# Transformer layers: attention, quantised feed-forward and mixture-of-experts on normalised tokens

A Trainium2 kernel in raw Bass, and a series of changes to it. Each change is traced through the code, then its result is given.

The kernel runs a sequence of phases (attention in a low-rank and a full form, a block-quantised feed-forward, and a routed expert layer) over 16 batches of 256 tokens held in `k.X`. In attention, each engine calls `walk`, which goes through the same `ORDER` list; an entry with stage s works on batch t - s at step t, so several batches are in flight, with a prologue, a `Fori` of three passes of three steps, and an epilogue. PSUM banks 2 to 7 form three pairs that the names in `BUFFERED` take in rotation, and `self.before` holds the semaphore count that frees the pair being taken. Queries and keys are split into bf16 pieces in `qs` and `ks`, transposed into `qT` and `kT` (three slots each), scored once as `nat` to get the row maximum and once as `s` for the exponentials. Named semaphores with counts proportional to the batch index order the engines, and a `Chain` semaphore orders dependent instructions on one engine.

## The inputs

The reference program's inputs, by name, type and shape:

~~~text
L0_attn_x: float32 [16, 256, 128]
L0_attn_Wqa: float32 [128, 64]
L0_attn_Wqb: float32 [64, 128]
L0_attn_Wkva: float32 [128, 32]
L0_attn_Wkvb: float32 [32, 64]
L0_attn_Wout: float32 [128, 128]
L0_attn_bout: float32 [128]
L0_ffn_w_gate: float32 [352, 128]
L0_ffn_w_up: float32 [352, 128]
L0_ffn_w_down: float32 [128, 352]
L1_attn_Wqkv: float32 [128, 384]
L1_attn_bqkv: float32 [384]
L1_attn_Wout: float32 [128, 128]
L1_attn_bout: float32 [128]
L1_ffn_router_w: float32 [8, 128]
L1_ffn_w_gate: float32 [8, 128, 512]
L1_ffn_w_up: float32 [8, 128, 512]
L1_ffn_w_down: float32 [8, 512, 128]
~~~

## The kernel

This version passes the check below. Parts that the changes do not touch are left out, as marked.

~~~python
from contextlib import ExitStack
import numpy as np
import concourse.bass as bass
from concourse import mybir
F32 = mybir.dt.float32
BF16 = mybir.dt.bfloat16
I32 = mybir.dt.int32
ALU = mybir.AluOpType
ACT = mybir.ActivationFunctionType
AX = mybir.AxisListType
P = 128
D = 128
B, S = 16, 256
NT = B * S // P
EPS = 1e-5
I0 = 352
BLK = 16
NBX, NBH = D // BLK, I0 // BLK
HC = [(0, 128), (128, 128), (256, 96)]
EXPO, HALF = 0x7F800000, 0x00400000
MAGIC = 1.5 * 2.0 ** 22
NUDGE = 1.0 - 2.0 ** -22
H, DH = 16, 8
SL = 64
QL, KVL = 64, 32
NEG = -1e30
NE, FF = 8, 512
FC = FF // P
GT = 4
NG = NT // GT
DR = D + 1
RING = 4
NS = 72
TABLES = P + 2 * P + 3 * 384
assert NS % RING == 0 and NS >= (2 * NT * P + NE * (P - 1)) // P
CR = 2
ROUND = 1.5 * 2.0 ** 23
def ds(start, n):
    return slice(start, start + n) if isinstance(start, int) else bass.ds(start, n)
class Chain:
    def __init__(self, eng, sem):
        self.eng, self.sem, self.base, self.n = eng, sem, 0, 0
    def did(self, ins):
        ins.then_inc(self.sem, 1)
        self.n += 1
    def settle(self):
        self.wait_ge(self.sem, self.base + self.n)
    def wait_ge(self, sem, value):
        self.eng.wait_ge(sem, value)
    def run(self, ins):
        self.did(ins)
        self.settle()
    def enter(self, i, per_pass):
        self.start = self.base + self.n
        self.base, self.n, self.per_pass = self.start + i * per_pass, 0, per_pass
    def leave(self, passes):
        assert self.n == self.per_pass, (self.n, self.per_pass)
        self.base, self.n = self.start + passes * self.per_pass, 0
def quantise(nc, ch, src, t, cols, free=None, read=None):
    c = slice(*cols)
    b = slice(cols[0] // BLK, cols[1] // BLK)
# ... lines 62 to 90 left out
QD = 6
def dequantise(nc, out, t, cols, minus, done):
    c = slice(*cols)
    b = slice(cols[0] // BLK, cols[1] // BLK)
    nb = (cols[1] - cols[0]) // BLK
    q = t["mg"][:, c]
    nc.gpsimd.tensor_tensor(q, t["xn"][:, c], t["mg"][:, c], ALU.subtract).then_inc(minus[0], 1)
    nc.gpsimd.wait_ge(*minus)
    nc.gpsimd.tensor_tensor(out[:, c].rearrange("p (n k) -> p n k", k=BLK), q.rearrange("p (n k) -> p n k", k=BLK),
                            t["scale"][:, b].unsqueeze(2).broadcast_to([P, nb, BLK]), ALU.mult).then_inc(done, 1)
class Stats:
    def __init__(self, k):
        self.k = k
        self.var = k.sem("variances_ready")
        self.std = k.sem("square_roots_ready")
        self.ready = k.sem("statistics_ready")
    def vector(self, eng, ch, phase):
# ... lines 108 to 114 left out
        ch.run(v.tensor_tensor(k.nt[:, :], k.nt[:, :], k.nt[:, :], ALU.mult))
        v.scalar_tensor_tensor(k.veps[:, :], k.nt[:, :], 0.25, k.veps[:, :], ALU.mult, ALU.add).then_inc(self.var, 1)
        eng.wait_ge(self.std, phase + 1)
        ch.run(v.reciprocal(k.rstd[:, :], k.std[:, :]))
# ... lines 119 to 123 left out
    def scalar(self, eng, phase):
        k = self.k
        eng.wait_ge(self.var, phase + 1)
        k.nc.scalar.activation(k.std[:, :], k.veps[:, :], ACT.Sqrt).then_inc(self.std, 1)
def bn_stats(k, tile):
    return k.nc.vector.bn_stats(k.bn[:, ds(tile, 1), :], k.X[:, ds(tile, 1), :])
def normalise(k, tile, out):
    return k.nc.vector.tensor_scalar(out, k.X[:, ds(tile, 1), :], k.mean[:, ds(tile, 1)],
                                     k.rstd[:, ds(tile, 1)], ALU.subtract, ALU.mult)
class Ffn:
    N = NT // 2
    XC, HC_, ALL = (0, 2 * D), (2 * D, 2 * D + 2 * I0), (0, 2 * D + 2 * I0)
# ... lines 136 to 167 left out
    def cols(self, x, h):
        return self.ALL if x and h else self.XC if x else self.HC_
    def vector(self, eng, ch):
        k, v = self.k, self.k.nc.vector
        x0, q0 = self.x0, self.q0
        def fn(z, x, h, back):
            if h:
                eng.wait_ge(self.s_silu, x0 + z - 1)
                v.tensor_tensor(k.xh[:, 2 * D:].rearrange("p (a b) -> p a b", a=2), k.sg[:, :, :],
                                k.PS[:, 2:4, 0:I0], ALU.mult).then_inc(self.s_h, 1)
                eng.wait_ge(self.s_h, x0 + z - 1)
            if x:
                eng.wait_ge(self.s_xn, x0 + z + 1)
            free = (self.s_scaled, q0 + z) if not isinstance(z, int) or z or self.run else None
            quantise(k.nc, ch, k.xh, k.qt, self.cols(x, h), free,
                     (self.s_xn_read, x0 + z + 1) if x else None).then_inc(self.s_rounded, 1)
            if back:
                self.add(eng, z - 3)
        self.rounds(eng, fn, ch, QD)
        self.add(eng, self.N - 1)
    def add(self, eng, i):
        k, v = self.k, self.k.nc.vector
        eng.wait_ge(self.s_y_ps, self.x0 + i + 1)
        v.scalar_tensor_tensor(k.X[:, ds(2 * i, 2), :], k.PS[:, 7, 0:256].rearrange("p (a b) -> p a b", a=2),
                               0.5, k.X[:, ds(2 * i, 2), :], ALU.mult, ALU.add).then_inc(self.s_added, 1)
        eng.wait_ge(self.s_added, self.x0 + i + 1)
        for j in range(2):
            bn_stats(k, 2 * i + j)
    def gpsimd(self, eng, ch):
        k = self.k
        x0, q0 = self.x0, self.q0
        def fn(z, x, h, back):
            eng.wait_ge(self.s_rounded, q0 + z + 1)
            if x and (not isinstance(z, int) or z or self.run):
                eng.wait_ge(self.s_xqT_ps, x0 + z)
            if back or (h and self.run):
                eng.wait_ge(self.s_hqT_ps, x0 + z - 2)
            dequantise(k.nc, k.xhq, k.qt, self.cols(x, h), (self.s_minus, q0 + z + 1), self.s_scaled)
        self.rounds(eng, fn)
    def tensor(self, eng):
        k, t = self.k, self.k.nc.tensor
        x0, q0 = self.x0, self.q0
        def fn(z, x, h, back):
            eng.wait_ge(self.s_scaled, q0 + z + 1)
            if x:
                for j in range(2):
                    last = t.transpose(k.PS[:, 4, j * P:(j + 1) * P], k.xhq[:, j * D:(j + 1) * D], k.ident[:, :])
                last.then_inc(self.s_xqT_ps, 1)
            if h:
                for j in range(2):
                    for c, (o, w) in enumerate(HC):
                        o += 2 * D + j * I0
                        last = t.transpose(k.PS[0:w, 5 + j, c * P:(c + 1) * P], k.xhq[:, o:o + w], k.ident[:, :])
                last.then_inc(self.s_hqT_ps, 1)
            if x:
                eng.wait_ge(self.s_xqT, x0 + z + 1)
                if not isinstance(z, int) or z or self.run:
                    eng.wait_ge(self.s_h, x0 + z)
                for j in range(2):
                    for w, bank in ((0, 0), (1, 2)):
                        last = t.matmul(k.PS[:, bank + j, 0:I0], k.xqT[:, j * P:(j + 1) * P], k.wguT[:, w, :],
                                        start=True, stop=True)
                last.then_inc(self.s_gu_ps, 1)
            if h:
                eng.wait_ge(self.s_hqT, x0 + z - 1)
                if back:
                    eng.wait_ge(self.s_added, x0 + z - 2)
                for j in range(2):
                    for c, (o, w) in enumerate(HC):
                        last = t.matmul(k.PS[:, 7, j * D:(j + 1) * D], k.hqT[0:w, j, c, :], k.wdT[0:w, c, :],
                                        start=c == 0, stop=c == 2)
                last.then_inc(self.s_y_ps, 1)
        self.rounds(eng, fn)
    def scalar(self, eng):
        k, s = self.k, self.k.nc.scalar
        x0, n = self.x0, self.N
        def normalised(i):
            for j in range(2):
                ins = s.activation(k.xh[:, j * D:(j + 1) * D], k.X[:, ds(2 * i + j, 1), :].squeeze(1), ACT.Identity,
                                   bias=k.nmr[:, ds(2 * i + j, 1)], scale=k.rstd[:, ds(2 * i + j, 1)])
            ins.then_inc(self.s_xn, 1)
        eng.wait_ge(self.k.sem("statistics_ready"), self.phase + 1)
        normalised(0)
        def fn(z, x, h, back):
            if x:
                if not (isinstance(z, int) and z == n - 1):
                    eng.wait_ge(self.s_xn_read, x0 + z + 1)
                    normalised(z + 1)
                eng.wait_ge(self.s_xqT_ps, x0 + z + 1)
                if not isinstance(z, int) or z or self.run:
                    eng.wait_ge(self.s_gu_ps, x0 + z)
                s.activation(k.xqT[:, :], k.PS[:, 4, 0:256], ACT.Copy).then_inc(self.s_xqT, 1)
            if h:
                eng.wait_ge(self.s_hqT_ps, x0 + z - 1)
                if back:
                    eng.wait_ge(self.s_y_ps, x0 + z - 2)
                s.activation(k.hqT[:, :, 0:2, :].rearrange("p a b c -> p a (b c)"), k.PS[:, 5:7, 0:256], ACT.Copy)
                s.activation(k.hqT[0:96, :, 2, :], k.PS[0:96, 5:7, 256:384], ACT.Copy).then_inc(self.s_hqT, 1)
            if x:
                eng.wait_ge(self.s_gu_ps, x0 + z + 1)
                if not isinstance(z, int) or z or self.run:
                    eng.wait_ge(self.s_h, x0 + z)
                s.activation(k.sg[:, :, :], k.PS[:, 0:2, 0:I0], ACT.Silu).then_inc(self.s_silu, 1)
        self.rounds(eng, fn)
class Attention:
    def __init__(self, k, run, low_rank):
        self.k, self.low, self.run = k, low_rank, run
        self.b0 = run * B
        name = "attn"
        self.KH = 8 if low_rank else H
        self.KP = self.KH * SL // P
        self.GV = 4 if low_rank else H
        self.W = D + (self.KH + self.GV) * DH
        self.NK0 = P if low_rank else S
        self.scale = DH ** -0.5 if low_rank else float(np.float32(1.0 / np.sqrt(D)))
        self.s_xn = k.sem(name + "_xn")
        self.s_xnT_ps = k.sem(name + "_xnT_ps")
        self.s_xnT = k.sem(name + "_xnT")
        self.s_low_ps = k.sem(name + "_low_ps")
        self.s_low = k.sem(name + "_low")
        self.s_proj_ps = k.sem(name + "_proj_ps")
        self.s_r = k.sem(name + "_r")
        self.s_v = k.sem(name + "_v")
        self.s_rope = k.sem(name + "_rope")
        self.s_split_q = k.sem(name + "_split_q")
        self.s_split_k = k.sem(name + "_split_k")
        self.s_kT = k.sem(f"attn_kT{run}")
        self.s_qT = k.sem(f"attn_qT{run}")
        self.s_go = k.sem("attn_go")
        self.s_nat_ps = k.sem(name + "_nat_ps")
        self.s_nat_read = k.sem(name + "_nat_read")
        self.s_m = k.sem(name + "_m")
        self.s_mT_ps = k.sem(name + "_mT_ps")
        self.s_mrow = k.sem(name + "_mrow")
        self.s_mput = k.sem(f"attn_mput{run}")
        self.s_s_ps = k.sem(name + "_s_ps")
        self.s_p = k.sem(name + "_p")
        self.s_pv = k.sem(name + "_pv")
        self.s_heads = k.sem(name + "_heads")
        self.s_back_ps = k.sem(name + "_back_ps")
        self.s_o = k.sem(name + "_o")
        self.s_oT_ps = k.sem(name + "_oT_ps")
        self.s_oT = k.sem(name + "_oT")
        self.s_y_ps = k.sem(name + "_y_ps")
        self.s_added = k.sem(name + "_added")
        self.s_zero = k.sem(name + "_zero")
        self.s_pool = k.sem(name + "_pool")
        self.before, self.bank, self.cleared = None, 2, None
    ORDER = [(4, "s", 5), (1, "xT"), (2, "nat", 0), (4, "s", 6), (3, "mT"), (4, "pv", 2), (1, "low"),
             (2, "nat", 1), (4, "s", 7), (1, "proj"), (2, "nat", 2), (4, "pv", 3), (4, "evac", 1), (3, "s", 0),
             (2, "nat", 3), (1, "rope"), (4, "back"), (4, "norm"), (3, "s", 1), (2, "nat", 4), (1, "split", 0),
             (3, "s", 2), (3, "pv", 0), (2, "nat", 5), (1, "split", 1), (3, "s", 3), (1, "stk", 0), (2, "nat", 6),
             (0, "x"), (4, "oT"), (3, "s", 4), (3, "pv", 1), (3, "evac", 0), (1, "stk", 1), (2, "nat", 7), (4, "y"),
             (2, "max"), (4, "add")]
    BUFFERED = ("xT", "proj", "s", "nat", "back")
    SMALL = ("low", "mT", "oT", "y")
    STEPS, FIRST, PASSES = B + 4, 7, 3
    def read(self, name, a, b):
        return {"s": (self.s_p, 8 * b + a + 1), "nat": (self.s_nat_read, 8 * b + a + 1),
                "back": (self.s_o, b + 1), "xT": (self.s_xnT, b + 1),
                "proj": (self.s_r, b + 1), "low": (self.s_low, b + 1), "mT": (self.s_mrow, b + 1),
                "oT": (self.s_oT, b + 1), "y": (self.s_added, b + 1)}[name]
    def users(self, t, names):
        for stage, name, *arg in self.ORDER:
            if name in names and (name != "low" or self.low):
                if not isinstance(t, int) or 0 <= t - stage - self.b0 < B:
                    yield name, arg[0] if arg else 0, t - stage
    def walk(self, eng, fn, ch=None, per=0):
        turn = 0
        def step(t, phase):
            nonlocal turn
            pairs, small = ([u for d in (2, 1) for u in self.users(t - d, names)] for names in (self.BUFFERED, self.SMALL))
            for stage, name, *arg in self.ORDER:
                b, a = t - stage, arg[0] if arg else 0
                if isinstance(t, int) and not 0 <= b - self.b0 < B:
                    continue
                self.before = self.cleared = None
                if name in self.BUFFERED:
                    self.bank = 2 + 2 * (turn % 3)
                    if len(pairs) >= 3:
                        self.before = self.read(*pairs[-3])
                    if name == "back":
                        self.back = self.bank
                    pairs.append((name, a, b))
                    turn += 1
                elif name in self.SMALL and (name != "low" or self.low):
                    if small:
                        self.cleared = self.read(*small[-1])
                    small.append((name, a, b))
                fn(name, a, b, (phase - stage) % 3)
        for t in range(self.FIRST):
            step(self.b0 + t, t)
        with eng.Fori(0, self.PASSES) as j:
            if ch:
                ch.enter(j, 3 * per)
            for i in range(3):
                step(3 * j + (self.b0 + self.FIRST + i), self.FIRST + i)
            if ch:
                ch.leave(self.PASSES)
        for t in range(self.FIRST + 3 * self.PASSES, self.STEPS):
            step(self.b0 + t, t)
    @staticmethod
    def later(b, n=1):
        return not isinstance(b, int) or b >= n
    def nat_cols(self):
        return [(S, P), (0, S)] if self.low else [(0, S), (S, S)]
    def s_cols(self):
        return [(P, 0, S), (0, P, P)] if self.low else [(0, 0, S), (S, 0, S)]
# ... lines 376 to 384 left out
    def masked(self, t, transposed):
        k = self.k
        for e, (cols, table) in enumerate(self.masks(transposed)):
            for u in range(2):
                rows = slice(SL * u, SL * u + SL)
                last = t.matmul(cols(k.PS[:, self.bank + u, :]), k.eye2[rows, e, :], table[rows], start=False,
                                stop=e == 1, skip_group_check=True)
        return last
    def tensor(self, eng):
        k, t = self.k, self.k.nc.tensor
        KP = self.KP
        eng.wait_ge(self.s_zero, 4 * self.run + 4)
        eng.wait_ge(self.s_pool, self.run + 1)
        def fn(name, a, b, p):
# ... lines 399 to 402 left out
            if name == "xT":
                eng.wait_ge(self.s_xn, b + 1)
                for j in range(2):
                    last = t.transpose(k.PS[:, self.bank, j * P:(j + 1) * P], k.xn[:, j, :], k.ident[:, :])
                last.then_inc(self.s_xnT_ps, 1)
            elif name == "low" and self.low:
                eng.wait_ge(self.s_xnT, b + 1)
                t.matmul(k.PS[0:QL + KVL, 1, 0:S], k.wa[:, :], k.xnT[:, :], start=True,
                         stop=True).then_inc(self.s_low_ps, 1)
            elif name == "proj":
                if self.low:
                    eng.wait_ge(self.s_low, b + 1)
                else:
                    eng.wait_ge(self.s_xnT, b + 1)
                for j in range(2):
                    tok = slice(j * P, (j + 1) * P)
                    if self.low:
                        t.matmul(k.PS[:, self.bank + j, 0:D], k.low[0:QL, tok], k.wb[0:QL, 0:D], start=True, stop=True)
                        last = t.matmul(k.PS[:, self.bank + j, D:D + 96], k.low[QL:QL + KVL, tok],
                                        k.wb[QL:QL + KVL, D:D + 96], start=True, stop=True)
                    else:
                        t.matmul(k.PS[:, self.bank + j, 0:3 * D], k.xnT[:, tok], k.wqkv[:, :], start=True, stop=False)
                        last = t.matmul(k.PS[:, self.bank + j, 0:3 * D], k.onesb[:, :], k.bias[:, 0:3 * D],
                                        start=False, stop=True)
                last.then_inc(self.s_proj_ps, 1)
            elif name == "nat":
                if a == 0:
                    eng.wait_ge(self.s_kT, 32 * (b - self.b0 + 1))
                    eng.wait_ge(self.s_qT, 32 * (b - self.b0 + 1))
                for j, (c, n) in enumerate(self.nat_cols()):
                    for u in range(2):
                        rows = slice(SL * u, SL * u + SL)
                        kg = (2 * a + u) // 4 if self.low else a
                        t.matmul(k.PS[:, self.bank + u, c:c + n], k.qT[p][rows, a, j * P:(j + 1) * P],
                                 k.kT[p][rows, kg, 0:n], start=j == 0, stop=False, skip_group_check=True)
                self.masked(t, False).then_inc(self.s_nat_ps, 1)
            elif name == "mT":
                eng.wait_ge(self.s_m, b + 1)
                bank = k.PS[0:32, 1, :].bitcast(BF16)
                for j in range(2):
                    last = t.transpose(bank[:, j * P:(j + 1) * P], k.mh[:, j, :], k.identb[:, :])
                last.then_inc(self.s_mT_ps, 1)
            elif name == "s":
                if a == 0:
                    eng.wait_ge(self.s_mput, 64 * (b - self.b0 + 1))
                for j, (c, q0, n) in enumerate(self.s_cols()):
                    for u in range(2):
                        rows = slice(SL * u, SL * u + SL)
                        kg = (2 * a + u) // 4 if self.low else a
                        t.matmul(k.PS[:, self.bank + u, c:c + n], k.kT[p][rows, kg, j * P:(j + 1) * P],
                                 k.qT[p][rows, a, q0:q0 + n], start=j == 0, stop=False, skip_group_check=True)
                self.masked(t, True).then_inc(self.s_s_ps, 1)
            elif name == "pv":
                eng.wait_ge(self.s_p, 8 * b + 2 * a + 2)
                if a == 0:
                    eng.wait_ge(self.s_v, b + 1)
                    if self.later(b):
                        eng.wait_ge(self.s_heads, 2 * b)
# ... lines 461 to 477 left out
            elif name == "oT":
                eng.wait_ge(self.s_o, b + 1)
                for j in range(2):
                    last = t.transpose(k.PS[:, 1, j * P:(j + 1) * P], k.o[:, j, :], k.ident[:, :])
# ... lines 482 to 491 left out
    def scalar(self, eng):
        k, s = self.k, self.k.nc.scalar
        def fn(name, a, b, p):
            if name == "xT":
                eng.wait_ge(self.s_xnT_ps, b + 1)
                if self.later(b):
                    eng.wait_ge(self.s_low_ps if self.low else self.s_proj_ps, b)
                s.activation(k.xnT[:, :], k.PS[:, self.bank, 0:S], ACT.Copy).then_inc(self.s_xnT, 1)
            elif name == "low" and self.low:
                eng.wait_ge(self.s_low_ps, b + 1)
                if self.later(b):
                    eng.wait_ge(self.s_proj_ps, b)
                s.activation(k.low[:, :], k.PS[0:QL + KVL, 1, 0:S], ACT.Copy).then_inc(self.s_low, 1)
            elif name == "proj":
                eng.wait_ge(self.s_proj_ps, b + 1)
                if self.later(b):
                    eng.wait_ge(self.s_split_q, b)
                    eng.wait_ge(self.s_split_k, b)
                    eng.wait_ge(self.s_v, b)
                s.activation(k.r0[:, :, 0:self.W], k.PS[:, self.bank:self.bank + 2, 0:self.W],
                             ACT.Copy).then_inc(self.s_r, 1)
            elif name == "mT":
                eng.wait_ge(self.s_mT_ps, b + 1)
                if self.later(b, self.b0 + 1):
                    eng.wait_ge(self.s_mput, 64 * (b - self.b0))
                s.activation(k.mrow[:, :], k.PS[0:32, 1, 0:P].bitcast(BF16), ACT.Copy).then_inc(self.s_mrow, 1)
            elif name == "s":
                eng.wait_ge(self.s_s_ps, 8 * b + a + 1)
                if a % 2 == 0 and (a >= 4 or self.later(b)):
                    eng.wait_ge(self.s_pv, 4 * b + a // 2 - 1)
                w = S + self.NK0
                s.activation(k.pt[:, a % 4, :, 0:w], k.PS[:, self.bank:self.bank + 2, 0:w], ACT.Exp,
                             scale=self.scale).then_inc(self.s_p, 1)
            elif name == "evac":
                eng.wait_ge(self.s_pv, 4 * b + 2 * a + 2)
                if a == 0 and self.later(b):
                    eng.wait_ge(self.s_back_ps, b)
                s.activation(k.heads[:, 2 * a:2 * a + 2, :], k.PS[:, 0, :].rearrange("p (g t) -> p g t", g=2),
                             ACT.Copy).then_inc(self.s_heads, 1)
            elif name == "oT":
                eng.wait_ge(self.s_oT_ps, b + 1)
                if self.later(b):
                    eng.wait_ge(self.s_y_ps, b)
                s.activation(k.oT[:, :], k.PS[:, 1, 0:S], ACT.Copy).then_inc(self.s_oT, 1)
        self.walk(eng, fn)
    def vector(self, eng, ch):
        k, v = self.k, self.k.nc.vector
        low, n = self.low, H + self.KH
        v.memset(k.qs[:, :, :].bitcast(F32), 0.0).then_inc(self.s_zero, 1)
        v.memset(k.vt[:, :, :, :], 0.0).then_inc(self.s_zero, 1)
        v.memset(k.v[2], 0.0).then_inc(self.s_zero, 1)
        eng.wait_ge(self.s_zero, 4 * self.run + 3)
        ch.did(v.memset(k.vt[:, :, :, DH:DH + 1], 1.0))
        v.memset(k.v[2][:, :, :, DH:DH + 1], 1.0).then_inc(self.s_zero, 1)
        qs = k.qs[:, :, :].rearrange("p a (h s d) -> p (a h) s d", s=8, d=DH)
        dq = k.dq[:, :, :, :].rearrange("p a h c -> p (a h) c")
# ... lines 548 to 550 left out
        def fn(name, a, b, p):
            if name == "x":
                if self.later(b):
                    eng.wait_ge(self.s_xnT_ps, b)
                for j in range(2):
                    last = normalise(k, 2 * (b - self.b0) + j, k.xn[:, j, :])
                last.then_inc(self.s_xn, 1)
            elif name == "rope" and low:
                eng.wait_ge(self.s_r, b + 1)
                if self.later(b):
                    eng.wait_ge(self.s_split_k, b)
                for j in range(2):
                    cs = k.cos[:, j, :].unsqueeze(1).broadcast_to([P, n, DH])
                    sn = k.sin[:, j, :].unsqueeze(1).broadcast_to([P, n, DH])
                    ch.did(v.tensor_tensor(k.rc[:, j, :, :], r0[:, j], cs, ALU.mult))
                    ch.did(v.tensor_tensor(k.rs[:, j, :, :], r0[:, j], sn, ALU.mult))
                ch.settle()
                rc, rs, rr = (x.rearrange("p a h c -> p (a h) c") for x in (k.rc[:, :, :, :], k.rs[:, :, :, :], r1))
                ch.did(v.tensor_tensor(rr[:, :, 0::2], rc[:, :, 0::2], rs[:, :, 1::2], ALU.subtract))
                v.tensor_tensor(rr[:, :, 1::2], rc[:, :, 1::2], rs[:, :, 0::2], ALU.add).then_inc(self.s_rope, 1)
            elif name == "split" and a == 0:
                if low:
                    ch.settle()
                    eng.wait_ge(self.s_rope, b + 1)
                else:
                    eng.wait_ge(self.s_r, b + 1)
                if self.later(b, self.b0 + 1):
                    eng.wait_ge(self.s_qT, 32 * (b - self.b0))
                for j in range(2):
                    ch.did(v.tensor_copy(qs[:, j * H:(j + 1) * H, 0:3, :],
                                         r[:, j, 0:H, :].unsqueeze(2).broadcast_to([P, H, 3, DH])))
                ch.settle()
                for j in range(2):
                    ch.did(v.tensor_tensor(k.dq[:, j], r[:, j, 0:H, :], qs[:, j * H:(j + 1) * H, 0, :], ALU.subtract))
                ch.settle()
            elif name == "split":
                ch.run(v.tensor_copy(qs[:, :, 3:6:2, :], dq.unsqueeze(2).broadcast_to([P, 2 * H, 2, DH])))
                v.tensor_tensor(qs[:, :, 4, :], dq, qs[:, :, 3, :], ALU.subtract).then_inc(self.s_split_q, 1)
            elif name == "nat":
                if a == 0 and self.later(b):
                    eng.wait_ge(self.s_m, b)
                eng.wait_ge(self.s_nat_ps, 8 * b + a + 1)
                two = k.PS[:, self.bank:self.bank + 2, :]
                if low:
                    out = k.m3.rearrange("p (u a) c -> p u a c", u=2)[:, :, a, :]
                    src = two[:, :, 0:3 * P].rearrange("p u (c x) -> p u c x", x=P)
                else:
                    out = k.m[:, :, :].rearrange("p j (u a) -> p u j a", u=2)[:, :, :, a]
                    src = two.rearrange("p u (j x) -> p u j x", j=2)
                v.tensor_reduce(out, src, AX.X, ALU.max).then_inc(self.s_nat_read, 1)
            elif name == "max":
                eng.wait_ge(self.s_nat_read, 8 * b + 8)
                if low:
                    ch.did(v.tensor_copy(k.m[:, 0, :], k.m3[:, :, 2]))
                    ch.run(v.tensor_tensor(k.m[:, 1, :], k.m3[:, :, 0], k.m3[:, :, 1], ALU.max))
                if self.later(b):
                    eng.wait_ge(self.s_mT_ps, b)
                m = k.m[:, :, :].rearrange("p j (u a) -> p (j u) a", u=2)
                mh = k.mh.rearrange("p j (u i a) -> p (j u) i a", u=2, i=2)
                ch.run(v.tensor_scalar(mh[:, :, 0, :], m, -1.0, None, ALU.mult))
                v.scalar_tensor_tensor(mh[:, :, 1, :], m, -1.0, mh[:, :, 0, :], ALU.mult,
                                       ALU.subtract).then_inc(self.s_m, 1)
            elif name == "norm":
                eng.wait_ge(self.s_back_ps, b + 1)
                if self.later(b):
                    eng.wait_ge(self.s_oT_ps, b)
                o = k.PS[:, self.back:self.back + 2, :].rearrange("p a (h c) -> p (a h) c", c=32)
                ch.run(v.reciprocal(k.den[:, :], o[:, :, 8]))
                v.tensor_tensor(k.o[:, :, :].rearrange("p a (h c) -> p (a h) c", c=DH), o[:, :, 0:DH],
                                k.den[:, :].unsqueeze(2).broadcast_to([P, 2 * H, DH]), ALU.mult).then_inc(self.s_o, 1)
            elif name == "add":
                eng.wait_ge(self.s_y_ps, b + 1)
                v.tensor_tensor(k.X[:, ds(2 * (b - self.b0), 2), :], k.X[:, ds(2 * (b - self.b0), 2), :],
                                k.PS[:, 1, 0:S].rearrange("p (a c) -> p a c", a=2), ALU.add).then_inc(self.s_added, 1)
                eng.wait_ge(self.s_added, b + 1)
                for j in range(2):
                    bn_stats(k, 2 * (b - self.b0) + j)
        self.walk(eng, fn, ch, (5 + 2 if low else 0) + 4 + 1 + 1 + 1)
    def gpsimd(self, eng, ch):
        k, g = self.k, self.k.nc.gpsimd
        KH, GV = self.KH, self.GV
        ch.run(g.memset(k.ks[:, :, :].bitcast(F32), 0.0))
        ks = k.ks[:, :, 0:KH * SL].rearrange("p a (h s d) -> p a h s d", s=8, d=DH)
        for j in range(2):
            ins = g.memset(ks[:, j, :, 6, 0:2], 1.0)
            if j == 0:
                ch.did(ins)
            else:
                ins.then_inc(self.s_pool, 1)
        ch.run(g.memset(k.gone[:, :], 1.0))
        eng.wait_ge(self.s_pool, self.run + 1)
        eng.wait_ge(self.s_zero, 4 * self.run + 4)
        def copy(out, x):
            return g.tensor_tensor(out, x, k.gone[:, :].unsqueeze(2).unsqueeze(3).broadcast_to(list(x.shape)), ALU.mult)
        dk = k.dk[:, 0:2 * KH * DH].rearrange("p (a h c) -> p a h c", a=2, c=DH)
        rv = k.r0[:, :, D + KH * DH:D + (KH + GV) * DH].rearrange("p a (g c) -> p a g c", c=DH)
        if self.low:
            rk = k.r1[:, :].rearrange("p (a h c) -> p a h c", a=2, c=DH)[:, :, H:H + KH, :]
        else:
            rk = k.r0[:, :, D:2 * D].rearrange("p a (h c) -> p a h c", c=DH)
        def fn(name, a, b, p):
            if name == "split" and a == 0:
                if self.low:
                    eng.wait_ge(self.s_rope, b + 1)
                else:
                    eng.wait_ge(self.s_r, b + 1)
                if self.later(b, self.b0 + 1):
                    eng.wait_ge(self.s_kT, 32 * (b - self.b0))
                for j in range(2):
                    ch.did(copy(ks[:, j, :, 2:5, :], rk[:, j].unsqueeze(2).broadcast_to([P, KH, 3, DH])))
                ch.settle()
                ch.run(g.tensor_tensor(dk, rk, ks[:, :, :, 2, :], ALU.subtract))
                for j in range(2):
                    ch.did(copy(ks[:, j, :, 0:6:5, :], dk[:, j].unsqueeze(2).broadcast_to([P, KH, 2, DH])))
                ch.settle()
                g.tensor_tensor(ks[:, :, :, 1, :], dk, ks[:, :, :, 0, :], ALU.subtract).then_inc(self.s_split_k, 1)
            elif name == "stk" and a == 0:
                eng.wait_ge(self.s_r, b + 1)
                if self.later(b, 3):
                    eng.wait_ge(self.s_pv, 4 * (b - 2))
                copy(k.v[p][:, :, 0:GV, 0:DH], rv).then_inc(self.s_v, 1)
        self.walk(eng, fn, ch, 5)
    def sync(self, sp):
        k = self.k
        def fn(name, a, b, p):
            if name == "stk":
                if self.later(b, 3):
                    sp.wait_ge(self.s_s_ps, 8 * (b - 2))
                    sp.sem_inc(self.s_go, 1)
                sp.wait_ge((self.s_split_k, self.s_split_q)[a], b + 1)
                sp.sem_inc(self.s_go, 1)
                src, dst, n, done = ((k.ks, k.kT[p], self.KP, self.s_kT), (k.qs, k.qT[p], 8, self.s_qT))[a]
                for j in range(2):
                    sp.dma_start_transpose(dst[:, 0:n, j * P:(j + 1) * P], src[:, j, 0:n * P]).then_inc(done, 16)
            if name == "mT":
                sp.wait_ge(self.s_mrow, b + 1)
                for u in range(2):
                    for i in range(2):
                        r = 16 * u + 8 * i
                        row = SL * u + 48 + i
                        sp.dma_start(k.qT[p][row:row + 1, :, :], k.mrow[r:r + 8, :]).then_inc(self.s_mput, 16)
        self.walk(sp, fn)
class Moe:
    def __init__(self, k, name, run):
        self.k, self.run = k, run
        self.s_xn = k.sem(name + "_xn")
        self.s_xnT_ps = k.sem(name + "_xnT_ps")
        self.s_xnT = k.sem(name + "_xnT")
        self.s_lg_ps = k.sem(name + "_lg_ps")
        self.s_lg = k.sem(name + "_lg")
# ... lines 701 to 724 left out
    def tensor(self, eng):
        k, t = self.k, self.k.nc.tensor
        def transposes(g, u):
            eng.wait_ge(self.s_xn, g + 1)
            for j in range(GT):
                last = t.transpose(k.PS[:, u, j * P:(j + 1) * P], k.xn4[:, u, j, :], k.ident[:, :])
            last.then_inc(self.s_xnT_ps, 1)
        def logits(g, u):
            eng.wait_ge(self.s_xnT, g + 1)
            eng.wait_ge(self.s_top, g - 1 + CR)
            for j in range(GT):
                last = t.matmul(k.PS[:, 2 + u, j * NE:(j + 1) * NE], k.xnTg[:, u, j * P:(j + 1) * P], k.rw[:, :],
                                start=True, stop=True)
            last.then_inc(self.s_lg_ps, 1)
# ... lines 739 to 753 left out
        def expert(n):
            return t.value_load(k.eid[0:1, ds(n, 1)], min_val=0, max_val=NE - 1)
        def xT(n, r, before, back):
            eng.wait_ge(self.s_ld[r], self.ld0 + 16 * before + 16)
            if back:
                eng.wait_ge(self.s_xT, n - 1)
            t.transpose(k.PS[:, 7 * (r % 2), 0:P], k.xs[:, r, 0:D], k.ident[:, :]).then_inc(self.s_xT_ps, 1)
        def up(n, p, w, e):
            if w == 0:
                eng.wait_ge(self.s_xT, n + 1)
                eng.wait_ge(self.s_silu, n - 1 + CR)
            else:
                eng.wait_ge(self.s_h, n - 1 + CR)
            t.matmul(k.PS[:, 1 + 2 * p + w, :], k.xTs[:, p, :], k.wgu[:, w, ds(e, 1), :].squeeze(1),
                     start=True, stop=True).then_inc((self.s_gate_ps, self.s_up_ps)[w], 1)
# ... lines 769 to 795 left out
    def scalar(self, eng):
        k, s = self.k, self.k.nc.scalar
        with eng.Fori(0, NG // 2) as m:
            for u in range(2):
                eng.wait_ge(self.s_xnT_ps, 2 * m + u + 1)
                s.activation(k.xnTg[:, u, :], k.PS[:, u, :], ACT.Copy).then_inc(self.s_xnT, 1)
        eng.wait_ge(self.s_lg, 1)
        s.activation(k.ex[:, :, :], k.lg[:, :, :], ACT.Exp).then_inc(self.s_e, 1)
        eng.sem_inc(self.s_silu, CR)
        eng.sem_inc(self.s_hT, CR)
        def xT(n, p, back):
            eng.wait_ge(self.s_xT_ps, n + 1)
            if back:
                eng.wait_ge(self.s_up_ps, n - 1)
            s.activation(k.xTs[:, p, :], k.PS[:, 7 * p, 0:P], ACT.Copy).then_inc(self.s_xT, 1)
        def silu(n, p):
            eng.wait_ge(self.s_gate_ps, n + 1)
            eng.wait_ge(self.s_h, n - 1 + CR)
            s.activation(k.sgs[:, p, :], k.PS[:, 1 + 2 * p, :], ACT.Silu).then_inc(self.s_silu, 1)
# ... lines 815 to 817 left out
        with eng.Fori(0, NS // RING) as m:
            for u in range(RING):
# ... lines 820 to 822 left out
                eng.wait_ge(self.s_y_ps, i - 1 + CR)
                s.activation(k.hTs[:, p, :], k.PS[:, 5, :], ACT.Copy).then_inc(self.s_hT, 1)
                xT(i + 2, p, True)
    def vector(self, eng, ch):
# ... lines 827 to 829 left out
        def tokens(g, u):
            for j in range(GT):
                last = normalise(k, g * GT + j, k.xn4[:, u, j, :])
            last.then_inc(self.s_xn, 1)
        def copied(g, u):
            eng.wait_ge(self.s_lg_ps, g + 1)
            v.tensor_copy(k.lg[:, ds(g * GT, GT), :],
                          k.PS[:, 2 + u, 0:GT * NE].rearrange("p (a b) -> p a b", b=NE)).then_inc(self.s_top, 1)
# ... lines 838 to 859 left out
        def h(n, p):
            eng.wait_ge(self.s_silu, n + 1 + CR)
            eng.wait_ge(self.s_up_ps, n + 1)
            eng.wait_ge(self.s_hT_ps, n - 1 + CR)
            v.tensor_tensor(k.hs[:, p, :], k.sgs[:, p, :], k.PS[:, 2 + 2 * p, :], ALU.mult).then_inc(self.s_h, 1)
# ... lines 865 to 876 left out
        with eng.Fori(0, NG // RING) as m:
            for u in range(RING):
                eng.wait_ge(self.s_ga[u], self.ga0 + 16 * m + 16)
                t0 = (RING * m + u) * GT
                for r, sem in ((0, self.s_half), (1, self.s_added)):
                    for j in range(GT):
                        x = k.X[:, ds(t0 + j, 1), :].squeeze(1)
                        v.scalar_tensor_tensor(x, k.yr[:, u, j, r, :], k.wt[:, r, ds(t0 + j, 1)], x,
                                               ALU.mult, ALU.add).then_inc(sem, 1)
                    eng.wait_ge(sem, t0 + GT)
                for j in range(GT):
                    bn_stats(k, t0 + j)
    def route(self, eng, ch):
        k, v = self.k, self.k.nc.vector
        lg, ex, oh, kk = k.lg[:, :, :], k.ex[:, :, :], k.oh, k.key[:, :, :]
        def bc(x):
            return x.unsqueeze(2).broadcast_to([P, NT, NE])
# ... lines 894 to 908 left out
        chosen = k.chosen[:, :].rearrange("p (t e) -> p t e", e=NE)
        v.tensor_tensor(chosen, oh[:, 0, :, :], oh[:, 1, :, :], ALU.add).then_inc(self.s_mask, 1)
        ch.run(v.tensor_tensor(k.mx[:, :], k.top[:, 0, :], k.top[:, 1, :], ALU.add))
        ch.run(v.reciprocal(k.mx[:, :], k.mx[:, :]))
# ... lines 913 to 965 left out
    def sync(self, sp):
        k = self.k
        for u in range(RING):
            sp.wait_ge(self.s_sc[u], self.sc0 + 32 * (NT // RING))
        for u in range(RING):
            sp.dma_start(k.xs[:, u, :], k.slots[u * P:(u + 1) * P, :]).then_inc(self.s_ld[u], 16)
        with sp.Fori(0, NS // RING) as m:
            for u in range(RING):
                i = RING * m + u
                sp.wait_ge(self.s_xT_ps, i + 1)
                sp.wait_ge(self.s_st[u], self.st0 + 16 * m + 16)
                sp.dma_start(k.xs[:, u, :], k.slots[ds((i + RING) * P, P), :]).then_inc(self.s_ld[u], 16)
        sp.wait_ge(self.s_h, NS + 1 + CR)
        for g in range(NG):
            u = g % RING
            if g >= RING:
                sp.wait_ge(self.s_added, (g - RING + 1) * GT)
            sp.dma_start(k.yr[:, u], k.outs[g * GT * P * 2:(g + 1) * GT * P * 2, :].rearrange(
                "(t p r) d -> p t (r d)", p=P, r=2)).then_inc(self.s_ga[u], 16)
        for u in range(RING):
            sp.wait_ge(self.s_ld[u], self.ld0 + 16 * (NS // RING) + 16)
class Core:
    def __init__(self, nc, ctx):
        self.nc, self.ctx, self.sems = nc, ctx, {}
        def sb(name, shape, dt=F32):
            return ctx.enter_context(nc.sbuf_tensor(name, shape, dt))
# ... lines 992 to 1053 left out
        self.slots = nc.dram_tensor("slots", ((NS + RING) * P, DR), F32, kind="Internal").ap()
        self.outs = nc.dram_tensor("outs", ((2 * NT + RING) * P, D), F32, kind="Internal").ap()
        self.PS = ctx.enter_context(nc.psum_tensor("PS", [P, 8, 512], F32))
    def sem(self, name):
        if name not in self.sems:
            self.sems[name] = self.ctx.enter_context(self.nc.semaphore(name))
        return self.sems[name]
NPH = 6
def build(nc, a, out):
    with ExitStack() as ctx:
# ... lines 1064 to 1075 left out
        ENGINES = 4
        NLOAD = 24
        def ended(eng, i):
            eng.drain().then_inc(s_phase, 1)
            eng.wait_ge(s_phase, ENGINES * (i + 1))
        block = ctx.enter_context(nc.Block())
        @block.sync
        def _(sp):
            n = 0
            def load(dst, src):
                nonlocal n
                sp.dma_start(dst, src).then_inc(s_w if n < NW_FIRST else s_w2, 16)
                n += 1
            def empty_slots():
                sl = k.slots.rearrange("(n p) d -> n p d", p=P)
                for i in range(0, NS + RING, RING):
                    sp.dma_start(sl[i:i + RING].rearrange("n p d -> p n d"),
                                 k.empty[:, :].rearrange("p (n d) -> p n d", d=DR)).then_inc(s_slots, 16)
# ... lines 1094 to 1181 left out
        def _(act):
            for i, ph in enumerate(kinds):
                stats.scalar(act, i)
                ph.scalar(act)
                ended(act, i)
# ... lines 1187 to 1205 left out
NW_FIRST = 6 + 1 + 2
NW_LOADS = 7 + 9 + 2 + 6 + NE
_SHAPE = (B, S, D)
def kernel(**inputs):
# ... lines 1210 to 1231 left out
    arrays["iota"] = _np.tile(_np.arange(NE, dtype=f), (P, 1))
# ... lines 1233 to 1243 left out
    args = {n: nc.dram_tensor(f"in_{n}", x.shape, _mybir.dt.from_np(x.dtype), kind="ExternalInput").ap()
            for n, x in arrays.items()}
    out = nc.dram_tensor("out_0", (B * S, D), _mybir.dt.float32, kind="ExternalOutput").ap()
# ... lines 1247 to 1250 left out
~~~

## The check

Each version is built for the chip and then run in the instruction-level simulator with its race detector on. The run must end, and the outputs must be finite and agree with the reference within bounds. A version can fail by a data race (a PSUM bank conflict among them), a semaphore race, a deadlock, NaN or inf, wrong values, a read of memory that it has not written, or a refusal by the build. The simulator fills memory that was never written with NaN and refuses most reads of bytes that still belong to an earlier tile.

## Change 1, to the kernel above

~~~diff
--- before.py
+++ after.py
@@ -291,9 +291,8 @@
         self.s_rope = k.sem(name + "_rope")
         self.s_split_q = k.sem(name + "_split_q")
         self.s_split_k = k.sem(name + "_split_k")
-        self.s_kT = k.sem(f"attn_kT{run}")
-        self.s_qT = k.sem(f"attn_qT{run}")
-        self.s_go = k.sem("attn_go")
+        self.s_stT_ps = k.sem(name + "_stT_ps")
+        self.s_stT = k.sem(name + "_stT")
         self.s_nat_ps = k.sem(name + "_nat_ps")
         self.s_nat_read = k.sem(name + "_nat_read")
         self.s_m = k.sem(name + "_m")
@@ -425,10 +424,17 @@
                         last = t.matmul(k.PS[:, self.bank + j, 0:3 * D], k.onesb[:, :], k.bias[:, 0:3 * D],
                                         start=False, stop=True)
                 last.then_inc(self.s_proj_ps, 1)
+            elif name == "stk":
+                eng.wait_ge((self.s_split_k, self.s_split_q)[a], b + 1)
+                src, n = ((k.ks, KP), (k.qs, 8))[a]
+                for j in range(2):
+                    bank = k.PS[:, self.bank + j, :].bitcast(BF16)
+                    for g in range(n):
+                        last = t.transpose(bank[:, g * P:(g + 1) * P], src[:, j, g * P:(g + 1) * P], k.identb[:, :])
+                last.then_inc(self.s_stT_ps, 1)
             elif name == "nat":
                 if a == 0:
-                    eng.wait_ge(self.s_kT, 32 * (b - self.b0 + 1))
-                    eng.wait_ge(self.s_qT, 32 * (b - self.b0 + 1))
+                    eng.wait_ge(self.s_stT, 2 * b + 2)
                 for j, (c, n) in enumerate(self.nat_cols()):
                     for u in range(2):
                         rows = slice(SL * u, SL * u + SL)
@@ -510,6 +516,16 @@
                     eng.wait_ge(self.s_v, b)
                 s.activation(k.r0[:, :, 0:self.W], k.PS[:, self.bank:self.bank + 2, 0:self.W],
                              ACT.Copy).then_inc(self.s_r, 1)
+            elif name == "stk":
+                eng.wait_ge(self.s_stT_ps, 2 * b + a + 1)
+                if self.later(b, 3):
+                    eng.wait_ge(self.s_s_ps, 8 * (b - 2))
+                dst, n = ((k.kT[p], self.KP), (k.qT[p], 8))[a]
+                bank = k.PS[:, self.bank:self.bank + 2, 0:n * P // 2].bitcast(BF16)
+                for j in range(2):
+                    ins = s.activation(dst[:, 0:n, j * P:(j + 1) * P], bank[:, j, :].rearrange("p (g t) -> p g t", t=P),
+                                       ACT.Copy)
+                ins.then_inc(self.s_stT, 1)
             elif name == "mT":
                 eng.wait_ge(self.s_mT_ps, b + 1)
                 if self.later(b, self.b0 + 1):
@@ -574,8 +590,8 @@
                     eng.wait_ge(self.s_rope, b + 1)
                 else:
                     eng.wait_ge(self.s_r, b + 1)
-                if self.later(b, self.b0 + 1):
-                    eng.wait_ge(self.s_qT, 32 * (b - self.b0))
+                if self.later(b):
+                    eng.wait_ge(self.s_stT_ps, 2 * b)
                 for j in range(2):
                     ch.did(v.tensor_copy(qs[:, j * H:(j + 1) * H, 0:3, :],
                                          r[:, j, 0:H, :].unsqueeze(2).broadcast_to([P, H, 3, DH])))
@@ -587,8 +603,6 @@
                 ch.run(v.tensor_copy(qs[:, :, 3:6:2, :], dq.unsqueeze(2).broadcast_to([P, 2 * H, 2, DH])))
                 v.tensor_tensor(qs[:, :, 4, :], dq, qs[:, :, 3, :], ALU.subtract).then_inc(self.s_split_q, 1)
             elif name == "nat":
-                if a == 0 and self.later(b):
-                    eng.wait_ge(self.s_m, b)
                 eng.wait_ge(self.s_nat_ps, 8 * b + a + 1)
                 two = k.PS[:, self.bank:self.bank + 2, :]
                 if low:
@@ -654,8 +668,8 @@
                     eng.wait_ge(self.s_rope, b + 1)
                 else:
                     eng.wait_ge(self.s_r, b + 1)
-                if self.later(b, self.b0 + 1):
-                    eng.wait_ge(self.s_kT, 32 * (b - self.b0))
+                if self.later(b):
+                    eng.wait_ge(self.s_stT_ps, 2 * b - 1)
                 for j in range(2):
                     ch.did(copy(ks[:, j, :, 2:5, :], rk[:, j].unsqueeze(2).broadcast_to([P, KH, 3, DH])))
                 ch.settle()
@@ -673,15 +687,6 @@
     def sync(self, sp):
         k = self.k
         def fn(name, a, b, p):
-            if name == "stk":
-                if self.later(b, 3):
-                    sp.wait_ge(self.s_s_ps, 8 * (b - 2))
-                    sp.sem_inc(self.s_go, 1)
-                sp.wait_ge((self.s_split_k, self.s_split_q)[a], b + 1)
-                sp.sem_inc(self.s_go, 1)
-                src, dst, n, done = ((k.ks, k.kT[p], self.KP, self.s_kT), (k.qs, k.qT[p], 8, self.s_qT))[a]
-                for j in range(2):
-                    sp.dma_start_transpose(dst[:, 0:n, j * P:(j + 1) * P], src[:, j, 0:n * P]).then_inc(done, 16)
             if name == "mT":
                 sp.wait_ge(self.s_mrow, b + 1)
                 for u in range(2):
~~~

The change moves the `stk` transposes of `k.ks` and `k.qs` from DMA to TensorE through PSUM, with ScalarE copying into `kT` and `qT`, and drops the `s_m` wait in `nat`. Two things are to be checked: whether the pair `self.bank` names at `stk` is free from the first transpose until `s_stT`, and whether `max` finishes reading `k.m` before the next batch's `nat` writes it.

`BUFFERED` still lists only "xT", "proj", "s", "nat" and "back", so for `stk` the function `walk` leaves `self.bank` as it was, does not advance `turn`, and sets `self.before` to None. At local step 1 only stages 0 and 1 are live. There "xT" takes turn 0 with banks 2 and 3, "proj" takes turn 1 with banks 4 and 5, and `stk` 0 and `stk` 1 both find `self.bank` at 4.

For the first batch ScalarE waits for `s_stT_ps` >= 1 and then copies bank 4 into `kT`. TensorE, having raised that count, waits for `s_split_q` alone and transposes `qs` into the same bank 4. VectorE raises `s_split_q` without looking at `s_stT`, so the read and the write are unordered. The PSUM page of the Trainium skill calls two engines on one bank and quadrant a collision.

The last read of `k.m` in `max` raises `s_m`, which `nat` no longer awaits; in the full form no `add` separates the two at local steps 2 and 3. That is a second fault, but the first `max` comes at local step 2, after the bank clash.

Verdict: it fails with a data race.

Result: the version failed with a data race.

~~~text
PsumBankConflict: PSUM bank conflict (core 0): Activation READ(PS) and the earlier PE WRITE(PS) both use PSUM bank 4, partitions 0-31, and nothing orders them: the earlier instruction is PE instruction #320 and engine Activation is only synchronized with PE instructions through #312. Two engines may not access one 2048-byte PSUM bank within the same 32-partition quadrant at the same time, reads included and whether or not their bytes overlap (here partitions 0-127 on PE and 0-127 on Activation): the bank is one single-ported RAM per partition and the hardware does not arbitrate. On trn2 the NEFF runs to completion and NRT reports TRAINIUM_NC_ERROR_TYPE_PSUM_COLLISION (NRT_EXEC_COMPLETED_WITH_ERR, code 1004), a colliding read can return corrupted data and a colliding Activation or DVE write is mostly dropped; measured for every pairing of a PE write, an Activation read or write and a DVE read or write in one block, clean across quadrants and across banks. Order the two with a semaphore wait, or put them on different banks. (neuron-cc's scheduler fences such pairs, in a pass concourse does not run; Tile serializes the accesses to each PSUM bank.)
[cut]
~~~

## Change 2, to the kernel above

~~~diff
--- before.py
+++ after.py
@@ -587,8 +587,6 @@
                 ch.run(v.tensor_copy(qs[:, :, 3:6:2, :], dq.unsqueeze(2).broadcast_to([P, 2 * H, 2, DH])))
                 v.tensor_tensor(qs[:, :, 4, :], dq, qs[:, :, 3, :], ALU.subtract).then_inc(self.s_split_q, 1)
             elif name == "nat":
-                if a == 0 and self.later(b):
-                    eng.wait_ge(self.s_m, b)
                 eng.wait_ge(self.s_nat_ps, 8 * b + a + 1)
                 two = k.PS[:, self.bank:self.bank + 2, :]
                 if low:
~~~

The change removes the VectorE wait on `s_m` that preceded the first `nat` reduction of each batch after the first. Two things are to be checked: whether at every step, prologue included, the last read of `k.m` in `max` is ordered before the next batch's `nat` writes `k.m`, and whether in the low-rank form both reads of `k.m3` in `max` finish before `nat` rewrites it.

In the full form `nat` writes `k.m` directly. The last reader in `max` is the `scalar_tensor_tensor` that raises `s_m`; the `ch.run` before it settles only the `tensor_scalar`. From local step 4 on, `add` follows `max` and VectorE waits there for its own `s_added`, which lies behind that reader.

At local steps 2 and 3 this help is absent. `max` of local batch 0 runs at local step 2, where `add` would have batch -2 and is skipped. At step 3 the next VectorE work is `nat` 0 of local batch 1, with one wait, `s_nat_ps` >= 8b + 1. TensorE reaches that matmul after "xT", whose `s_xn` count was raised by `x` at step 2, ahead of `max`; "mT", which awaits `s_m`, comes later in `ORDER`. So no wait covers the final read of `k.m`, and the reduction's write to `k.m` is unordered against it.

In the low-rank form `nat` writes `k.m3`. Its two readers are a `ch.did` and a `ch.run`, and the settle waits for both, so that place holds.

Verdict: it fails with a data race.

Result: the version failed with a data race.

~~~text
RaceCondition: Single-core race (core 0)
WRITE(m) without proper synchronization with prior op READ(m) which is DVE instruction #1541, but this WRITE is only synchronized with DVE instructions through #1540.
Prior Instruction I-4835 : DVE TensorScalarPtr wait:S[vector_chain]>=588 out=[dt.bfloat16@hqT_set+8:[[1536, 128], [16, 4], [1, 8]]] in=[dt.float32@m_set:[[32, 128], [1, 32]], -1, dt.bfloat16@hqT_set:[[1536, 128], [16, 4], [1, 8]]] op0=AluOpType.mult reverse0=False op1=AluOpType.subtract reverse1=False apply_transpose=False is_tensor_scalar_addr=False is_scalar_tensor_tensor=True is_tensor_tensor_scan=False negate_second_output=False  update:S[attn_m]++1
[cut]
~~~

## Change 3, to the kernel above

~~~diff
--- before.py
+++ after.py
@@ -313,15 +313,15 @@
         self.s_zero = k.sem(name + "_zero")
         self.s_pool = k.sem(name + "_pool")
         self.before, self.bank, self.cleared = None, 2, None
-    ORDER = [(4, "s", 5), (1, "xT"), (2, "nat", 0), (4, "s", 6), (3, "mT"), (4, "pv", 2), (1, "low"),
-             (2, "nat", 1), (4, "s", 7), (1, "proj"), (2, "nat", 2), (4, "pv", 3), (4, "evac", 1), (3, "s", 0),
-             (2, "nat", 3), (1, "rope"), (4, "back"), (4, "norm"), (3, "s", 1), (2, "nat", 4), (1, "split", 0),
-             (3, "s", 2), (3, "pv", 0), (2, "nat", 5), (1, "split", 1), (3, "s", 3), (1, "stk", 0), (2, "nat", 6),
-             (0, "x"), (4, "oT"), (3, "s", 4), (3, "pv", 1), (3, "evac", 0), (1, "stk", 1), (2, "nat", 7), (4, "y"),
-             (2, "max"), (4, "add")]
+    ORDER = [(0, "x"), (3, "s", 5), (0, "xT"), (1, "nat", 0), (3, "s", 6), (2, "mT"), (3, "pv", 2), (0, "low"),
+             (1, "nat", 1), (3, "s", 7), (0, "proj"), (1, "nat", 2), (3, "pv", 3), (3, "evac", 1), (2, "s", 0),
+             (1, "nat", 3), (0, "rope"), (2, "s", 1), (3, "back"), (1, "nat", 4), (3, "norm"), (0, "split", 0),
+             (2, "s", 2), (2, "pv", 0), (1, "nat", 5), (0, "split", 1), (2, "s", 3), (0, "stk", 0), (1, "nat", 6),
+             (3, "oT"), (2, "s", 4), (2, "pv", 1), (2, "evac", 0), (0, "stk", 1), (1, "nat", 7), (3, "y"),
+             (1, "max"), (3, "add")]
     BUFFERED = ("xT", "proj", "s", "nat", "back")
     SMALL = ("low", "mT", "oT", "y")
-    STEPS, FIRST, PASSES = B + 4, 7, 3
+    STEPS, FIRST, PASSES = B + 3, 6, 3
     def read(self, name, a, b):
         return {"s": (self.s_p, 8 * b + a + 1), "nat": (self.s_nat_read, 8 * b + a + 1),
                 "back": (self.s_o, b + 1), "xT": (self.s_xnT, b + 1),
@@ -587,8 +587,6 @@
                 ch.run(v.tensor_copy(qs[:, :, 3:6:2, :], dq.unsqueeze(2).broadcast_to([P, 2 * H, 2, DH])))
                 v.tensor_tensor(qs[:, :, 4, :], dq, qs[:, :, 3, :], ALU.subtract).then_inc(self.s_split_q, 1)
             elif name == "nat":
-                if a == 0 and self.later(b):
-                    eng.wait_ge(self.s_m, b)
                 eng.wait_ge(self.s_nat_ps, 8 * b + a + 1)
                 two = k.PS[:, self.bank:self.bank + 2, :]
                 if low:
~~~

The change shortens the attention pipeline by one stage, placing `x` and `xT` in one step, reorders `ORDER`, adjusts `STEPS` and `FIRST`, and drops the `s_m` wait in `nat`. Two things are to be checked: whether `max` finishes reading `k.m` before the next batch's `nat` writes it at every step, and whether every engine's waits can be met in the new order, with `nat` 4 between `back` and `norm`.

In the full form the last reader of `k.m` is the `scalar_tensor_tensor` in `max`, near the end of a step. The next step opens with `x`, whose second `normalise` raises `s_xn`. TensorE waits for `s_xn` >= b + 1 at "xT" and only then goes on to `nat` 0, whose `s_nat_ps` VectorE awaits before writing `k.m`. The PSUM page of the Trainium skill gives VectorE a strict FIFO queue, so that `normalise` finishes behind `max`. This covers local batches 1 to 14. For batch 15 there is no `x`, but `add` at local step 15 waits for `s_added` after `max`. In the low-rank form `ch.run` settles both reads of `k.m3`.

`x` waits for `s_xnT_ps` >= b, raised one step earlier, and precedes "xT". `nat` 4 takes the pair of `nat` 3, already reduced. `norm` needs `s_back_ps` from a `back` issued before `nat` 4 and reads `self.back`; `nat` 5 takes that pair after `s_o`. "mT" still precedes `s` 0, and `pv` 3 precedes `stk` 0. Steps 6 + 9 + 4 make 19, so all 16 batches finish stage 3.

Verdict: it passes the check.

Result: the version passed the check.

## Change 4, to the kernel above

~~~diff
--- before.py
+++ after.py
@@ -661,14 +661,14 @@
                 ch.settle()
                 ch.run(g.tensor_tensor(dk, rk, ks[:, :, :, 2, :], ALU.subtract))
                 for j in range(2):
-                    ch.did(copy(ks[:, j, :, 0:6:5, :], dk[:, j].unsqueeze(2).broadcast_to([P, KH, 2, DH])))
+                    ch.did(g.tensor_copy(ks[:, j, :, 0:6:5, :], dk[:, j].unsqueeze(2).broadcast_to([P, KH, 2, DH])))
                 ch.settle()
                 g.tensor_tensor(ks[:, :, :, 1, :], dk, ks[:, :, :, 0, :], ALU.subtract).then_inc(self.s_split_k, 1)
             elif name == "stk" and a == 0:
                 eng.wait_ge(self.s_r, b + 1)
                 if self.later(b, 3):
                     eng.wait_ge(self.s_pv, 4 * (b - 2))
-                copy(k.v[p][:, :, 0:GV, 0:DH], rv).then_inc(self.s_v, 1)
+                g.tensor_copy(k.v[p][:, :, 0:GV, 0:DH], rv).then_inc(self.s_v, 1)
         self.walk(eng, fn, ch, 5)
     def sync(self, sp):
         k = self.k
~~~

The change replaces two GpSimd multiplications by `k.gone` with `tensor_copy`, for slots 0 and 5 of `ks` and for `k.v[p]`. Two things are to be checked: whether `tensor_copy` accepts these strided and broadcast views and writes the same converted values as the multiplication, and whether the `ch` count, `s_split_k` and `s_v` still order each copy before its readers.

The output `ks[:, j, :, 0:6:5, :]` has shape [P, KH, 2, DH], slots 0 and 5, and the source `dk[:, j].unsqueeze(2).broadcast_to([P, KH, 2, DH])` has the same shape with step 0 in the third dim. `k.v[p][:, :, 0:GV, 0:DH]` and `rv` are both [P, 2, GV, DH]. These are the views the multiplication took; only the operand `k.gone` is gone. That operand held 1.0 from `g.memset(k.gone[:, :], 1.0)`. The GPSIMD page of the Trainium skill lists `tensor_copy` among that engine's operations and says ordinary elementwise work computes in fp32, so multiplying by 1.0 left each value as it was, and the conversion on output is the same.

Each copy into `ks` still passes through `ch.did`. The step counts 2 + 1 + 2 = 5, matching `self.walk(eng, fn, ch, 5)`. `ch.settle()` waits for both copies before the subtraction that reads slot 0 and raises `s_split_k`, which `sync` awaits before its transposes. The copy into `k.v[p]` still raises `s_v`; `pv` 0 waits for b + 1, and the `s_pv` wait ahead of it still guards slot reuse.

Verdict: it passes the check.

Result: the version passed the check.

## Change 5, on top of change 3

~~~diff
--- before.py
+++ after.py
@@ -291,9 +291,8 @@
         self.s_rope = k.sem(name + "_rope")
         self.s_split_q = k.sem(name + "_split_q")
         self.s_split_k = k.sem(name + "_split_k")
-        self.s_kT = k.sem(f"attn_kT{run}")
-        self.s_qT = k.sem(f"attn_qT{run}")
-        self.s_go = k.sem("attn_go")
+        self.s_stT_ps = k.sem(name + "_stT_ps")
+        self.s_stT = k.sem(name + "_stT")
         self.s_nat_ps = k.sem(name + "_nat_ps")
         self.s_nat_read = k.sem(name + "_nat_read")
         self.s_m = k.sem(name + "_m")
@@ -319,12 +318,12 @@
              (2, "s", 2), (2, "pv", 0), (1, "nat", 5), (0, "split", 1), (2, "s", 3), (0, "stk", 0), (1, "nat", 6),
              (3, "oT"), (2, "s", 4), (2, "pv", 1), (2, "evac", 0), (0, "stk", 1), (1, "nat", 7), (3, "y"),
              (1, "max"), (3, "add")]
-    BUFFERED = ("xT", "proj", "s", "nat", "back")
+    BUFFERED = ("xT", "proj", "s", "nat", "stk", "back")
     SMALL = ("low", "mT", "oT", "y")
     STEPS, FIRST, PASSES = B + 3, 6, 3
     def read(self, name, a, b):
         return {"s": (self.s_p, 8 * b + a + 1), "nat": (self.s_nat_read, 8 * b + a + 1),
-                "back": (self.s_o, b + 1), "xT": (self.s_xnT, b + 1),
+                "stk": (self.s_stT, 2 * b + a + 1), "back": (self.s_o, b + 1), "xT": (self.s_xnT, b + 1),
                 "proj": (self.s_r, b + 1), "low": (self.s_low, b + 1), "mT": (self.s_mrow, b + 1),
                 "oT": (self.s_oT, b + 1), "y": (self.s_added, b + 1)}[name]
     def users(self, t, names):
@@ -425,10 +424,17 @@
                         last = t.matmul(k.PS[:, self.bank + j, 0:3 * D], k.onesb[:, :], k.bias[:, 0:3 * D],
                                         start=False, stop=True)
                 last.then_inc(self.s_proj_ps, 1)
+            elif name == "stk":
+                eng.wait_ge((self.s_split_k, self.s_split_q)[a], b + 1)
+                src, n = ((k.ks, KP), (k.qs, 8))[a]
+                for j in range(2):
+                    bank = k.PS[:, self.bank + j, :].bitcast(BF16)
+                    for g in range(n):
+                        last = t.transpose(bank[:, g * P:(g + 1) * P], src[:, j, g * P:(g + 1) * P], k.identb[:, :])
+                last.then_inc(self.s_stT_ps, 1)
             elif name == "nat":
                 if a == 0:
-                    eng.wait_ge(self.s_kT, 32 * (b - self.b0 + 1))
-                    eng.wait_ge(self.s_qT, 32 * (b - self.b0 + 1))
+                    eng.wait_ge(self.s_stT, 2 * b + 2)
                 for j, (c, n) in enumerate(self.nat_cols()):
                     for u in range(2):
                         rows = slice(SL * u, SL * u + SL)
@@ -510,6 +516,16 @@
                     eng.wait_ge(self.s_v, b)
                 s.activation(k.r0[:, :, 0:self.W], k.PS[:, self.bank:self.bank + 2, 0:self.W],
                              ACT.Copy).then_inc(self.s_r, 1)
+            elif name == "stk":
+                eng.wait_ge(self.s_stT_ps, 2 * b + a + 1)
+                if self.later(b, 3):
+                    eng.wait_ge(self.s_s_ps, 8 * (b - 2))
+                dst, n = ((k.kT[p], self.KP), (k.qT[p], 8))[a]
+                bank = k.PS[:, self.bank:self.bank + 2, 0:n * P // 2].bitcast(BF16)
+                for j in range(2):
+                    ins = s.activation(dst[:, 0:n, j * P:(j + 1) * P], bank[:, j, :].rearrange("p (g t) -> p g t", t=P),
+                                       ACT.Copy)
+                ins.then_inc(self.s_stT, 1)
             elif name == "mT":
                 eng.wait_ge(self.s_mT_ps, b + 1)
                 if self.later(b, self.b0 + 1):
@@ -574,8 +590,8 @@
                     eng.wait_ge(self.s_rope, b + 1)
                 else:
                     eng.wait_ge(self.s_r, b + 1)
-                if self.later(b, self.b0 + 1):
-                    eng.wait_ge(self.s_qT, 32 * (b - self.b0))
+                if self.later(b):
+                    eng.wait_ge(self.s_stT_ps, 2 * b)
                 for j in range(2):
                     ch.did(v.tensor_copy(qs[:, j * H:(j + 1) * H, 0:3, :],
                                          r[:, j, 0:H, :].unsqueeze(2).broadcast_to([P, H, 3, DH])))
@@ -652,8 +668,8 @@
                     eng.wait_ge(self.s_rope, b + 1)
                 else:
                     eng.wait_ge(self.s_r, b + 1)
-                if self.later(b, self.b0 + 1):
-                    eng.wait_ge(self.s_kT, 32 * (b - self.b0))
+                if self.later(b):
+                    eng.wait_ge(self.s_stT_ps, 2 * b - 1)
                 for j in range(2):
                     ch.did(copy(ks[:, j, :, 2:5, :], rk[:, j].unsqueeze(2).broadcast_to([P, KH, 3, DH])))
                 ch.settle()
@@ -671,15 +687,6 @@
     def sync(self, sp):
         k = self.k
         def fn(name, a, b, p):
-            if name == "stk":
-                if self.later(b, 3):
-                    sp.wait_ge(self.s_s_ps, 8 * (b - 2))
-                    sp.sem_inc(self.s_go, 1)
-                sp.wait_ge((self.s_split_k, self.s_split_q)[a], b + 1)
-                sp.sem_inc(self.s_go, 1)
-                src, dst, n, done = ((k.ks, k.kT[p], self.KP, self.s_kT), (k.qs, k.qT[p], 8, self.s_qT))[a]
-                for j in range(2):
-                    sp.dma_start_transpose(dst[:, 0:n, j * P:(j + 1) * P], src[:, j, 0:n * P]).then_inc(done, 16)
             if name == "mT":
                 sp.wait_ge(self.s_mrow, b + 1)
                 for u in range(2):
~~~

The change moves the `stk` transposes from DMA to TensorE through PSUM, lists `stk` in `BUFFERED`, and has ScalarE copy the results into `kT` and `qT`. Two things are to be checked: whether the bank rotation and `read` waits keep each `stk` pair exclusive until `s_stT`, also across `Fori` passes, and whether the `s_stT_ps`, `s_stT` and `s_s_ps` thresholds protect `ks`, `qs`, `kT` and `qT` without a deadlock.

A full step now has 21 buffered users and a `Fori` pass has 63, both multiples of 3, so the rotation repeats across passes. `stk` 0 follows `s` 2, `nat` 5 and `s` 3, so `pairs[-3]` gives it the pair of `s` 2 behind `s_p`. `nat` 6 and `s` 4 take the other two pairs. `stk` 1 gets the pair of `stk` 0 with `self.before` at (`s_stT`, 2b + 1), and the next "xT" gets that of `stk` 1 behind 2b + 2. Eight bf16 blocks of 128 fill 2048 bytes, one bank.

Each batch adds 2 to `s_stT_ps` and 2 to `s_stT`. `nat` 0 awaits 2b + 2, both copies. VectorE awaits 2b before rewriting `qs` and GpSimd 2b - 1 before rewriting `ks`: the transposes of batch b - 1 that read each. ScalarE awaits `s_s_ps` >= 8(b - 2), all eight `s` of batch b - 3, before refilling its `kT` and `qT` slot; the last of those, `s` 7, is issued before `stk` 0 in the same step. The splits look back one step, and TensorE's `stk` 1 needs `split` 1, earlier in `ORDER`, and a copy whose transposes it has already issued, so no circle forms.

Verdict: it passes the check.

Result: the version passed the check.

## Change 6, on top of change 5

~~~diff
--- before.py
+++ after.py
@@ -628,7 +628,7 @@
                 eng.wait_ge(self.s_back_ps, b + 1)
                 if self.later(b):
                     eng.wait_ge(self.s_oT_ps, b)
-                o = k.PS[:, self.back:self.back + 2, :].rearrange("p a (h c) -> p (a h) c", c=32)
+                o = k.PS[:, self.bank:self.bank + 2, :].rearrange("p a (h c) -> p (a h) c", c=32)
                 ch.run(v.reciprocal(k.den[:, :], o[:, :, 8]))
                 v.tensor_tensor(k.o[:, :, :].rearrange("p a (h c) -> p (a h) c", c=DH), o[:, :, 0:DH],
                                 k.den[:, :].unsqueeze(2).broadcast_to([P, 2 * H, DH]), ALU.mult).then_inc(self.s_o, 1)
~~~

The change makes `norm` read the attention output from the PSUM pair at `self.bank` instead of the one recorded in `self.back`. Two things are to be checked: whether `self.bank`, when the VectorE walk reaches `norm`, names the pair that `back` wrote for the same batch, and whether the waits on `s_back_ps` and `s_o` order the reads in `norm` against every TensorE write to the pair it reads.

`walk` sets `self.bank` for every buffered name on every engine, and `ORDER` has "back", then "nat" 4, then "norm". At local step 3, the first with a `norm`, 33 turns are past; `back` takes turn 44, banks 6 and 7, and `nat` 4 takes turn 45, banks 2 and 3. So `norm` reads banks 2 and 3.

In the low-rank form `nat_cols` fills columns 0 to 383. Columns 384 to 511 there were last filled at turn 3 by `stk` 1 of the first batch, eight bf16 blocks of `qs`. VectorE writes slots 0 to 5 of `qs`; slots 6 and 7 stay zero, and transposed they are partitions 48-63 and 112-127. `o[:, :, 8]` picks columns 392, 424, 456 and 488 in both banks, so `reciprocal` meets 0.0 and puts infinities into `den`, which the next instruction reads.

VectorE awaited `s_nat_ps` for `nat` 4 before `norm`. The pair's next writer, `s` 3, stands behind `nat` 5, whose `self.before` is the `s_o` count of `back`. The accesses are ordered; the contents belong to another product.

Verdict: it produces NaN or inf.

Result: the version produced NaN or inf.

~~~text
NonfiniteError: den has 2088 nonfinite elements, 6.3720703125%
~~~
